# A change to a kernel

A Trainium2 kernel in Tile for eight cores. Each change is traced through the code before it is run; then its result is given, and at the end why.

## The inputs

From the reference program:

~~~python
kernel_name = 'mk_cond_seq_d1_seqx_r4_8a4a62'
~~~

The reference program's inputs, by name, type and shape, before any split over the cores:

~~~text
x: bfloat16 [16, 256, 256]
cond_1024: bfloat16 [16, 256]
L0_cond_adaln_mamba_w: bfloat16 [256, 768]
L0_cond_adaln_mamba_b: bfloat16 [768]
L0_cond_adaln_mlp_w: bfloat16 [256, 768]
L0_cond_adaln_mlp_b: bfloat16 [768]
L0_cond_mlp_w1: bfloat16 [256, 512]
L0_cond_mlp_w2: bfloat16 [256, 512]
L0_cond_mlp_w3: bfloat16 [512, 256]
L0_cond_fwd_in_w: bfloat16 [256, 1024]
L0_cond_fwd_xproj_w: bfloat16 [512, 640]
L0_cond_fwd_dt_bias: bfloat16 [512]
L0_cond_fwd_A_log: bfloat16 [512, 64]
L0_cond_fwd_D: bfloat16 [512]
L0_cond_fwd_out_w: bfloat16 [512, 256]
L0_cond_bwd_in_w: bfloat16 [256, 1024]
L0_cond_bwd_xproj_w: bfloat16 [512, 640]
L0_cond_bwd_dt_bias: bfloat16 [512]
L0_cond_bwd_A_log: bfloat16 [512, 64]
L0_cond_bwd_D: bfloat16 [512]
L0_cond_bwd_out_w: bfloat16 [512, 256]
~~~

## The kernel

This version passes the check below. Lines that stand in the diff are not repeated here, as marked.

~~~python
# ... lines 1 to 4 stand in the diff
ACTF = mybir.ActivationFunctionType
ENG = mybir.EngineType
EPS = 1e-5
PRE = "L0_cond_"
DIRS = ("fwd", "bwd")
# ... lines 10 to 16 stand in the diff
def kernel(tc, ins, outs):
# ... lines 18 to 27 stand in the diff
        ones = cp.tile([1, 128], BF, name="ones")
        nc.gpsimd.memset(IJ[:], 0.0)
        def diag(ap, n, base, step):
            nc.gpsimd.affine_select(out=ap, in_=ap, pattern=[[step, n]], compare_op=ALU.not_equal, fill=1.0, base=base, channel_multiplier=1)
        diag(IJ[:, 0, :], 128, 0, -1)
        diag(IJ[:, 1, 0:64], 64, -63, 1)
        diag(IJ[:, 1, 64:128], 64, -127, 1)
        diag(IJ[:, 2, 64:128], 64, 0, -1)
        diag(IJ[:, 2, 0:64], 64, -64, -1)
        nc.gpsimd.memset(M32[:], 0.0)
        for l in range(4):
            diag(M32[:], 32, -32 * l, -1)
        nc.gpsimd.memset(M64[:], 0.0)
# ... lines 41 to 51 stand in the diff
            dtX[d] = cp.tile([128, 8, L], BF, name=f"dtX_{d}")
            Ut[d] = cp.tile([128, 4, 512], BF, name=f"Ut_{d}")
# ... lines 54 to 65 stand in the diff
            rs = pool.tile([128, 4], F32, name=f"rs_{name}")
            xn = pool.tile([128, 4, 256], BF, name=f"xn_{name}")
            for k in range(4):
# ... lines 69 to 322 stand in the diff
        ):
            def tmisc():
                return ps2.tile([128, 512], F32, name="tmisc")
            w1 = tp.tile([128, 2, 512], BF, name="w1")
            w2 = tp.tile([128, 2, 512], BF, name="w2")
            w3 = tp.tile([128, 4, 256], BF, name="w3")
            nc.sync.dma_start(out=w1[:], in_=W["mlp_w1"].rearrange("(k p) n -> p k n", p=128))
            nc.sync.dma_start(out=w2[:], in_=W["mlp_w2"].rearrange("(k p) n -> p k n", p=128))
            nc.sync.dma_start(out=w3[:], in_=W["mlp_w3"].rearrange("(k p) n -> p k n", p=128))
            for f, d in enumerate(DIRS):
                yg[d] = tp.tile([128, 4, T], BF, name=f"yg_{d}")
                for tb in range(4):
                    ps = tmisc()
                    for dg in range(4):
                        o = ps[:, dg * 128:(dg + 1) * 128]
                        nc.tensor.matmul(o, lhsT=ysb[d][:, tb, dg * 128:(dg + 1) * 128], rhs=IJ[:, (2, 0)[f], :], start=True, stop=False)
                        nc.tensor.matmul(o, lhsT=dD[d][:, dg, :], rhs=xs[d][:, dg, tb * 128:(tb + 1) * 128], start=False, stop=True)
                    s = slice(tb * 128, (tb + 1) * 128)
                    nc.vector.tensor_tensor(out=yg[d][:, :, s], in0=ps[:].rearrange("p (g t) -> p g t", g=4), in1=sz[d][:, :, s], op=ALU.mult)
            ob = tp.tile([128, 4, 256], BF, name="ob")
            for k in range(4):
                ps = tmisc()
                for dg in range(4):
                    nc.tensor.matmul(ps[:, :256], lhsT=yg["bwd"][:, dg, k * 128:(k + 1) * 128], rhs=ow["bwd"][:, dg, :], start=(dg == 0), stop=(dg == 3))
                nc.vector.tensor_copy(out=ob[:, k, :], in_=ps[:, :256])
            x1 = tp.tile([128, 4, 256], F32, name="x1")
            for k in range(4):
                ps = tmisc()
                nc.tensor.matmul(ps[:, :256], lhsT=IJ[:, 1, :], rhs=ob[:, 3 - k, :], start=True, stop=False)
                for dg in range(4):
                    nc.tensor.matmul(ps[:, :256], lhsT=yg["fwd"][:, dg, k * 128:(k + 1) * 128], rhs=ow["fwd"][:, dg, :], start=False, stop=(dg == 3))
                nc.vector.tensor_tensor(out=x1[:, k, :], in0=ps[:, :256], in1=g1[:], op=ALU.mult)
                nc.vector.tensor_tensor(out=x1[:, k, :], in0=x1[:, k, :], in1=xt[:, k, :], op=ALU.add)
            xn2 = layernorm(tp, x1, "ln2")
            h2T = tp.tile([128, 2, 4, 128], BF, name="h2T")
            for dm in range(2):
                ps = tmisc()
                for tb in range(4):
                    nc.tensor.matmul(ps[:, tb * 128:(tb + 1) * 128], lhsT=xn2[:, tb, dm * 128:(dm + 1) * 128], rhs=IJ[:, 0, :], start=True, stop=True)
                for bp in range(2):
                    s = slice(bp * 64, bp * 64 + 64)
                    nc.vector.tensor_scalar(out=h2T[:, dm, :, s], in0=ps[:].rearrange("p (k t) -> p k t", k=4)[:, :, s], scalar1=m2[:, 2 + dm, bp:bp + 1], scalar2=m2[:, dm, bp:bp + 1], op0=ALU.mult, op1=ALU.add)
            gT = tp.tile([128, 4, T], BF, name="gT")
            for m in range(4):
                p1 = tmisc()
                for k in range(2):
                    nc.tensor.matmul(p1[:], lhsT=w1[:, k, m * 128:(m + 1) * 128], rhs=h2T[:, k].rearrange("p a b -> p (a b)"), start=(k == 0), stop=(k == 1))
                sg1 = tp.tile([128, T], BF, name="sg1", bufs=2)
                nc.scalar.activation(out=sg1[:], in_=p1[:], func=ACTF.Silu)
                p2 = tmisc()
                for k in range(2):
                    nc.tensor.matmul(p2[:], lhsT=w2[:, k, m * 128:(m + 1) * 128], rhs=h2T[:, k].rearrange("p a b -> p (a b)"), start=(k == 0), stop=(k == 1))
                nc.vector.tensor_tensor(out=gT[:, m, :], in0=p2[:], in1=sg1[:], op=ALU.mult)
            fin = tp.tile([128, 4, 256], BF, name="fin")
            for k in range(4):
                ps = tmisc()
                for m in range(4):
                    nc.tensor.matmul(ps[:, :256], lhsT=gT[:, m, k * 128:(k + 1) * 128], rhs=w3[:, m, :], start=(m == 0), stop=(m == 3))
                ft = tp.tile([128, 256], F32, name="ft", bufs=2)
                nc.vector.tensor_tensor(out=ft[:], in0=ps[:, :256], in1=g2[:], op=ALU.mult)
                nc.vector.tensor_tensor(out=fin[:, k, :], in0=ft[:], in1=x1[:, k, :], op=ALU.add)
            every = tp.tile([128, 8, 1024], BF, name="every")
            with tc.collective(replica_groups=[list(range(8))], shared_outs=[every[:]], sems=1) as cc:
                (recv,) = cc.sems
                cc.remote_dma_broadcast_einops(every[:], fin[:].rearrange("p k d -> p (k d)"), remote_sem=recv, repeat="R p f -> S p R f")
                cc.wait_inc(recv, 16, acquire=[every[:]])
            for r in range(8):
                for bp in range(2):
                    eng = (nc.sync, nc.scalar)[(r + bp) % 2]
                    eng.dma_start(out=out[2 * r + 1 - bp].rearrange("(k p) d -> p k d", p=64), in_=every[bp * 64:bp * 64 + 64, r, :].rearrange("p (k d) -> p k d", k=4))
~~~

## The check

Each version is built for the chip and then run in the instruction-level simulator with its race detector on. The run must end, and the outputs must be finite and agree with the reference within bounds. A version can fail by a data race, a semaphore race, a deadlock, NaN or inf, wrong values, a read of memory that it has not written, or a refusal by the build. The simulator fills memory that was never written with NaN and refuses most reads of bytes that still belong to an earlier tile. Tile gives a tile its slot at its first write; tiles of one tag take their slots in the order in which the code first writes them, while other ready work may be reordered; a deadlock over slots is found when the kernel is built. The race detector takes semaphore waits and drains, with what follows from them, as order. Queue order serves between TensorE's matmuls and transposes, except in the row-tile case below; on another engine it does not order a compute instruction's write after an earlier compute instruction's read, whatever the distance. It also counts as data races, when nothing orders them, two engines on one PSUM bank and 32-partition quadrant, reads included; two matmuls from different row tiles of one tiling mode into one bank and quadrant; and two Pool instructions in which different Q7 cores both read or both write the same 16 partitions, the cores being counted from each operand's start partition. A wait on an engine's compute instruction covers its earlier compute instructions. Most reads of SBUF or PSUM bytes last written under another tensor's name are refused, padding included.

## Change 1, to the kernel above

~~~diff
--- before.py
+++ after.py
@@ -1,4 +1,4 @@
-from concourse import bass, mybir
+from concourse import mybir
 BF = mybir.dt.bfloat16
 F32 = mybir.dt.float32
 ALU = mybir.AluOpType
@@ -10,7 +10,6 @@
 T = 512
 L = 256
 TC = 8
-NCH = L // TC
 def input_shard_spec():
     ax = ("core_a", "core_b", "hbm")
     return {"x": (ax, None, None), "cond_1024": (ax, None)}
@@ -18,10 +17,7 @@
     nc = tc.nc
     W = {k[len(PRE):]: v[:] for k, v in ins.items() if k.startswith(PRE)}
     x, cond, out = ins["x"][:], ins["cond_1024"][:], outs[0][:]
-    with (
-        tc.sbuf_pool(name="const", bufs=1) as cp,
-        tc.tile_pool(name="dram", bufs=1, space=bass.MemoryType.DRAM) as dp,
-    ):
+    with tc.sbuf_pool(name="const", bufs=1) as cp:
         IJ = cp.tile([128, 3, 128], BF, name="IJ")
         M32 = cp.tile([128, 32], BF, name="M32")
         M64 = cp.tile([128, 64], BF, name="M64")
@@ -41,11 +37,11 @@
         for l in range(2):
             diag(M64[:], 64, -64 * l, -1)
         nc.gpsimd.memset(ones[:], 1.0)
+        mhalf = cp.tile([128, 4], F32, name="mhalf")
+        nc.gpsimd.memset(mhalf[:], -0.5)
         xt = cp.tile([128, 4, 256], BF, name="xt")
-        for bp in range(2):
-            nc.sync.dma_start(out=xt[bp * 64:bp * 64 + 64], in_=x[1 - bp].rearrange("(k p) d -> p k d", p=64))
         ow, dD = {}, {}
-        xs, sz, dtX, Ut, Ax, dcb, yg, ysb, CT = {}, {}, {}, {}, {}, {}, {}, {}, {}
+        xs, sz, dtX, Ut, Ax, dcb, yg, ysb, CT, bc = {}, {}, {}, {}, {}, {}, {}, {}, {}, {}
         for d in DIRS:
             xs[d] = cp.tile([128, 4, T], BF, name=f"xs_{d}")
             sz[d] = cp.tile([128, 4, T], BF, name=f"sz_{d}")
@@ -54,12 +50,13 @@
             Ax[d] = cp.tile([128, 2, 8, 64], BF, name=f"Ax_{d}")
             dcb[d] = cp.tile([128, 4, 64], BF, name=f"dcb_{d}")
             CT[d] = cp.tile([128, L], BF, name=f"CT_{d}")
+            bc[d] = cp.tile([128, 4, 128], BF, name=f"bc_{d}")
             ysb[d] = cp.tile([128, 4, 512], BF, name=f"ysb_{d}")
-            nc.gpsimd.memset(Ax[d][:], 0.0)
+            dD[d] = cp.tile([128, 4, 128], BF, name=f"dD_{d}")
+            ow[d] = cp.tile([128, 4, 256], BF, name=f"ow_{d}")
         g1 = cp.tile([128, 256], F32, name="g1")
         g2 = cp.tile([128, 256], F32, name="g2")
         m2 = cp.tile([128, 4, 2], F32, name="m2")
-        bxd = dp.tile([2, 4, 2, 128, 32 * 64], BF, name="bxd")
         def layernorm(pool, src, name):
             st = pool.tile([128, 4, 6], F32, name=f"st_{name}")
             mv = pool.tile([128, 4, 2], F32, name=f"mv_{name}")
@@ -69,254 +66,347 @@
                 nc.vector.bn_stats(out=st[:, k, :], in_=src[:, k, :])
                 nc.vector.bn_aggr(out=mv[:, k, :], in_=st[:, k, :])
             nc.vector.tensor_scalar(out=rs[:], in0=mv[:, :, 1], scalar1=EPS, scalar2=None, op0=ALU.add)
-            nc.scalar.activation(out=rs[:], in_=rs[:], func=ACTF.Ln)
-            nc.scalar.activation(out=rs[:], in_=rs[:], func=ACTF.Exp, scale=-0.5)
+            nc.gpsimd.tensor_tensor(out=rs[:], in0=rs[:], in1=mhalf[:], op=ALU.pow)
             for k in range(4):
                 nc.vector.tensor_scalar(out=xn[:, k, :], in0=src[:, k, :], scalar1=mv[:, k, 0:1], scalar2=rs[:, k:k + 1], op0=ALU.subtract, op1=ALU.mult)
             return xn
+        CH = [2, 2, 4, 4, 4] + [TC] * (L // TC - 2)
+        CT0 = [sum(CH[:c]) for c in range(len(CH))]
+        CHUNK = [c for c, n in enumerate(CH) for _ in range(n)]
+        ORDER = [(c, f, g0, r) for c, n in enumerate(CH) for f in range(2) for g0 in range(0, 8, 16 // n) for r in range(2)]
+        Bx, E, A, Y, H, TMP, Cx = {}, {}, {}, {}, {}, {}, {}
         with (
-            tc.sbuf_pool(name="pre", bufs=1) as pp,
-            tc.psum_pool(name="psP", bufs=6) as ps0,
+            tc.sbuf_pool(name="early", bufs=1) as ep,
+            tc.psum_pool(name="psA", bufs=2) as psA,
+            tc.manual_schedule(engines={ENG.PE, ENG.DVE, ENG.Activation, ENG.Pool}),
         ):
-            def misc():
-                return ps0.tile([128, 512], F32, name="misc")
-            zero = pp.tile([128, 2048], BF, name="zero")
-            nc.vector.memset(zero[:], 0.0)
-            for di in range(2):
-                nc.gpsimd.dma_start(out=bxd[di].rearrange("a h p f -> p (a h) f"), in_=zero[:].unsqueeze(1).to_broadcast([128, 8, 2048]))
-            cT = pp.tile([128, 2, 2], BF, name="cT")
-            for k in range(2):
-                for bp in range(2):
-                    nc.scalar.dma_start(out=cT[:, k, bp:bp + 1], in_=cond[1 - bp, k * 128:(k + 1) * 128].unsqueeze(1))
-            adw, adb, inw, xpw, alog, dtb, Dk = {}, {}, {}, {}, {}, {}, {}
-            for s in ("mamba", "mlp"):
-                adw[s] = pp.tile([128, 2, 768], BF, name=f"adw_{s}")
-                nc.scalar.dma_start(out=adw[s][:], in_=W[f"adaln_{s}_w"].rearrange("(k p) n -> p k n", p=128))
-                adb[s] = pp.tile([1, 768], BF, name=f"adb_{s}")
-                nc.scalar.dma_start(out=adb[s][:], in_=W[f"adaln_{s}_b"].unsqueeze(0))
-            for d in DIRS:
-                inw[d] = pp.tile([128, 2, 1024], BF, name=f"inw_{d}")
-                nc.sync.dma_start(out=inw[d][:], in_=W[f"{d}_in_w"].rearrange("(k p) n -> p k n", p=128))
-                xpw[d] = pp.tile([128, 4, 640], BF, name=f"xpw_{d}")
-                nc.sync.dma_start(out=xpw[d][:], in_=W[f"{d}_xproj_w"].rearrange("(k p) n -> p k n", p=128))
-                alog[d] = pp.tile([128, 8, 64], BF, name=f"alog_{d}")
-                for r in range(2):
+            emitted = 0
+            def make_B(d, tb, h, lo, hi, eng):
+                if lo == 0:
+                    Bx[d, tb, h] = ep.tile([128, 32, 64], BF, name=f"Bx_{d}", bufs=2)
+                n = hi - lo
+                eng.tensor_tensor(out=Bx[d, tb, h][:, lo:hi], in0=bc[d][:, tb, 0:64].unsqueeze(1).to_broadcast([128, n, 64]), in1=M64[:, 32 * h + lo:32 * h + hi].unsqueeze(2).to_broadcast([128, n, 64]), op=ALU.mult)
+            def put_C(d, tb, h):
+                view = Cx[d, h][:].rearrange("p (t s) -> p t s", s=65)[:, :, 32 * h]
+                t0 = tb * 64 + h * 32
+                nc.gpsimd.tensor_copy(out=view, in_=CT[d][:, t0:t0 + 32])
+            def make_E(d, c, eng):
+                e = E[d, c] = ep.tile([128, 8, TC, 32], BF, name=f"E_{d}", bufs=2)
+                n, t0 = CH[c], CT0[c]
+                eng.tensor_tensor(out=e[:, :, 0:n], in0=dtX[d][:, :, t0:t0 + n].unsqueeze(3).to_broadcast([128, 8, n, 32]), in1=M32[:].unsqueeze(1).unsqueeze(1).to_broadcast([128, 8, n, 32]), op=ALU.mult)
+            def bank():
+                nonlocal emitted
+                if emitted >= len(ORDER):
+                    return
+                c, f, g0, r = ORDER[emitted]
+                emitted += 1
+                d, n = DIRS[f], CH[c]
+                G = 16 // n
+                if g0 == 0 and r == 0:
+                    A[d, c] = ep.tile([128, TC, 512], BF, name=f"A_{d}", bufs=3)
+                ag = psA.tile([128, 512], F32, name="arg")
+                R = slice(r * 64, r * 64 + 64)
+                for g in range(G):
                     for b in range(2):
-                        nc.scalar.dma_start(out=alog[d][(2 * r + b) * 32:(2 * r + b + 1) * 32], in_=W[f"{d}_A_log"].rearrange("(g r p) s -> r p g s", r=2, p=32)[r])
-                dtb[d] = pp.tile([128, 4], BF, name=f"dtb_{d}")
-                nc.scalar.dma_start(out=dtb[d][:], in_=W[f"{d}_dt_bias"].rearrange("(k p) -> p k", p=128))
-                Dk[d] = pp.tile([128, 4], BF, name=f"Dk_{d}")
-                nc.scalar.dma_start(out=Dk[d][:], in_=W[f"{d}_D"].rearrange("(k p) -> p k", p=128))
-                dD[d] = cp.tile([128, 4, 128], BF, name=f"dD_{d}")
-                ow[d] = cp.tile([128, 4, 256], BF, name=f"ow_{d}")
-                nc.sync.dma_start(out=ow[d][:], in_=W[f"{d}_out_w"].rearrange("(k p) n -> p k n", p=128))
-            def modvec(s, m):
+                        nc.tensor.matmul(ag[b * 64:b * 64 + 64, g * 32 * n:(g + 1) * 32 * n], lhsT=Ax[d][R, b, g0 + g, :], rhs=E[d, c][R, g0 + g, 0:n].rearrange("p t e -> p (t e)"), start=True, stop=True)
+                o = A[d, c][:, 0:n].rearrange("p t (g r e) -> p g t r e", g=8, r=2)[:, g0:g0 + G, :, r, :]
+                nc.scalar.activation(out=o, in_=ag[:].rearrange("p (g t e) -> p g t e", g=G, t=n), func=ACTF.Exp, scale=-1.0)
+                if g0 + G == 8 and r == 1 and c + 2 < len(CH):
+                    make_E(d, c + 2, nc.gpsimd)
+            with (
+                tc.sbuf_pool(name="pre", bufs=1) as pp,
+                tc.psum_pool(name="psP", bufs=6) as ps0,
+            ):
+                def misc():
+                    return ps0.tile([128, 512], F32, name="misc")
+                def load(eng, dst, src):
+                    eng.dma_start(out=dst, in_=src)
+                def kp(w):
+                    return w.rearrange("(k p) n -> p k n", p=128)
+                adw, inw, xpw, alog, dtb, Dk, adT, adr = {}, {}, {}, {}, {}, {}, {}, {}
+                c2 = pp.tile([2, 256], BF, name="c2")
+                for s in ("mamba", "mlp"):
+                    adw[s] = pp.tile([128, 2, 768], BF, name=f"adw_{s}")
+                    adT[s] = pp.tile([128, 4], BF, name=f"adT_{s}")
+                    adr[s] = pp.tile([1, 256], BF, name=f"adr_{s}")
+                for d in DIRS:
+                    inw[d] = pp.tile([128, 2, 1024], BF, name=f"inw_{d}")
+                    xpw[d] = pp.tile([128, 4, 640], BF, name=f"xpw_{d}")
+                    alog[d] = pp.tile([128, 4, 64], BF, name=f"alog_{d}")
+                    dtb[d] = pp.tile([128, 4], BF, name=f"dtb_{d}")
+                    Dk[d] = pp.tile([128, 4], BF, name=f"Dk_{d}")
+                load(nc.sync, xt[0:64], x[1].rearrange("(k p) d -> p k d", p=64))
+                load(nc.scalar, xt[64:128], x[0].rearrange("(k p) d -> p k d", p=64))
+                load(nc.scalar, c2[:], cond)
+                load(nc.sync, adw["mamba"][:], kp(W["adaln_mamba_w"]))
+                load(nc.scalar, adT["mamba"][:], W["adaln_mamba_b"][0:512].rearrange("(k p) -> p k", p=128))
+                for d in DIRS:
+                    load(nc.sync, alog[d][:], kp(W[f"{d}_A_log"]))
+                    load(nc.scalar, dtb[d][:], W[f"{d}_dt_bias"].rearrange("(k p) -> p k", p=128))
+                for d in DIRS:
+                    load(nc.sync, inw[d][:], kp(W[f"{d}_in_w"]))
+                for d in DIRS:
+                    load(nc.sync, xpw[d][:], kp(W[f"{d}_xproj_w"]))
+                for d in DIRS:
+                    load(nc.sync, Dk[d][:], W[f"{d}_D"].rearrange("(k p) -> p k", p=128))
+                load(nc.sync, adw["mlp"][:], kp(W["adaln_mlp_w"]))
+                load(nc.sync, adT["mlp"][:], W["adaln_mlp_b"][0:512].rearrange("(k p) -> p k", p=128))
+                for s in ("mamba", "mlp"):
+                    load(nc.sync, adr[s][:], W[f"adaln_{s}_b"][512:768].unsqueeze(0))
+                for d in DIRS:
+                    load(nc.sync, ow[d][:], kp(W[f"{d}_out_w"]))
+                wz = ysb["fwd"][:, 0, :]
+                nc.vector.memset(wz, 0.0)
                 ps = misc()
-                for c in range(4):
-                    o = ps[:, 2 * c:2 * c + 2]
-                    for k in range(2):
-                        nc.tensor.matmul(o, lhsT=adw[s][:, k, c * 128:(c + 1) * 128], rhs=cT[:, k, :], start=(k == 0), stop=False)
-                    nc.tensor.matmul(o, lhsT=adb[s][:, c * 128:(c + 1) * 128], rhs=ones[:, 0:2], start=False, stop=True)
-                pv = ps[:, 0:8].rearrange("p (c b) -> p c b", c=4)
-                nc.vector.tensor_copy(out=m[:, 0:2, :], in_=pv[:, 0:2, :])
-                nc.vector.tensor_scalar(out=m[:, 2:4, :], in0=pv[:, 2:4, :], scalar1=1.0, scalar2=None, op0=ALU.add)
-            cB = pp.tile([128, 2, 128], BF, name="cB")
-            def gate(s, g):
+                for _ in range(14):
+                    nc.tensor.matmul(ps[:], lhsT=ysb["fwd"][:, 0, 0:128], rhs=wz, start=True, stop=True)
+                S = pp.tile([128, 2, 2, 128], BF, name="S")
+                nc.gpsimd.memset(S[:], 0.0)
+                for jj in range(2):
+                    for b in range(2):
+                        nc.gpsimd.tensor_copy(out=S[:, jj, b, :].rearrange("p (r c e) -> p r c e", r=2, c=2)[:, :, b, :], in_=IJ[:, 0, jj * 64:jj * 64 + 64].rearrange("p (r e) -> p r e", r=2))
+                st = pp.tile([128, 4, 6], F32, name="st")
+                mv = pp.tile([128, 4, 2], F32, name="mv")
+                rs = pp.tile([128, 4], F32, name="rs")
+                xn = pp.tile([128, 4, 256], BF, name="xn")
+                for k in range(4):
+                    nc.vector.bn_stats(out=st[:, k, :], in_=xt[:, k, :])
+                    nc.vector.bn_aggr(out=mv[:, k, :], in_=st[:, k, :])
+                nc.vector.tensor_scalar(out=rs[:], in0=mv[:, :, 1], scalar1=EPS, scalar2=None, op0=ALU.add)
+                nc.gpsimd.tensor_tensor(out=rs[:], in0=rs[:], in1=mhalf[:], op=ALU.pow)
+                cT = pp.tile([128, 2, 2], BF, name="cT")
+                cB = pp.tile([128, 2, 2, 64], BF, name="cB")
                 ps = misc()
                 for k in range(2):
-                    nc.tensor.matmul(ps[:, :256], lhsT=cB[:, k, :], rhs=adw[s][:, k, 512:768], start=(k == 0), stop=False)
-                nc.tensor.matmul(ps[:, :256], lhsT=ones[:], rhs=adb[s][:, 512:768], start=False, stop=True)
-                nc.vector.tensor_copy(out=g[:], in_=ps[:, :256])
-            m1 = pp.tile([128, 4, 2], F32, name="m1")
-            modvec("mamba", m1)
-            xn = layernorm(pp, xt, "ln1")
-            hT = {d: pp.tile([128, 2, 4, 2, 64], BF, name=f"hT_{d}") for d in DIRS}
-            for tb in range(4):
-                for dm in range(2):
-                    ps = misc()
-                    nc.tensor.matmul(ps[:, :256], lhsT=xn[:, tb, dm * 128:(dm + 1) * 128], rhs=IJ[:, 0:2, :].rearrange("p a b -> p (a b)"), start=True, stop=True)
-                    for f, d in enumerate(DIRS):
-                        for bp in range(2):
-                            nc.vector.tensor_scalar(out=hT[d][:, dm, (tb, 3 - tb)[f], bp, :], in0=ps[:, f * 128 + bp * 64:f * 128 + bp * 64 + 64], scalar1=m1[:, 2 + dm, bp:bp + 1], scalar2=m1[:, dm, bp:bp + 1], op0=ALU.mult, op1=ALU.add)
-            for d in DIRS:
-                for m in range(8):
+                    nc.tensor.matmul(ps[:, 2 * k:2 * k + 2], lhsT=c2[:, k * 128:(k + 1) * 128], rhs=IJ[0:2, 2, 64:66], start=True, stop=True)
+                for bp in range(2):
+                    nc.vector.tensor_copy(out=cT[:, :, bp], in_=ps[:, 0:4].rearrange("p (k b) -> p k b", k=2)[:, :, 1 - bp])
+                def modvec(s, m):
+                    ps = misc()
+                    for c in range(4):
+                        o = ps[:, 2 * c:2 * c + 2]
+                        for k in range(2):
+                            nc.tensor.matmul(o, lhsT=adw[s][:, k, c * 128:(c + 1) * 128], rhs=cT[:, k, :], start=(k == 0), stop=(k == 1))
+                    pv = ps[:, 0:8].rearrange("p (c b) -> p c b", c=4)
+                    nc.vector.tensor_tensor(out=m[:], in0=pv, in1=adT[s][:].unsqueeze(2).to_broadcast([128, 4, 2]), op=ALU.add)
+                    nc.vector.tensor_scalar(out=m[:, 2:4, :], in0=m[:, 2:4, :], scalar1=1.0, scalar2=None, op0=ALU.add)
+                def gate(s, g):
+                    ps = misc()
+                    for k in range(2):
+                        nc.tensor.matmul(ps[:, :256], lhsT=cB[:, k].rearrange("p b i -> p (b i)"), rhs=adw[s][:, k, 512:768], start=(k == 0), stop=False)
+                    nc.tensor.matmul(ps[:, :256], lhsT=ones[:], rhs=adr[s][:], start=False, stop=True)
+                    nc.scalar.activation(out=g[:], in_=ps[:, :256], func=ACTF.Copy)
+                def inproj(d, m, silu):
                     ps = misc()
                     for k in range(2):
                         nc.tensor.matmul(ps[:], lhsT=inw[d][:, k, m * 128:(m + 1) * 128], rhs=hT[d][:, k].rearrange("p a b t -> p (a b t)"), start=(k == 0), stop=(k == 1))
-                    nc.scalar.activation(out=(xs if m < 4 else sz)[d][:, m % 4, :], in_=ps[:], func=ACTF.Silu)
-            for di, d in enumerate(DIRS):
-                u = pp.tile([128, 4, T], BF, name=f"u_{d}")
-                dt = pp.tile([128, 4, T], BF, name=f"dt_{d}")
-                for m in range(4):
+                    if silu:
+                        nc.scalar.activation(out=xs[d][:, m, :], in_=ps[:], func=ACTF.Silu)
+                    else:
+                        nc.vector.tensor_copy(out=sz[d][:, m - 4, :], in_=ps[:])
+                u = {d: pp.tile([128, 4, T], BF, name=f"u_{d}") for d in DIRS}
+                dt = {d: pp.tile([128, 4, T], BF, name=f"dt_{d}") for d in DIRS}
+                Ae = {d: pp.tile([128, 4, 64], BF, name=f"Ae_{d}") for d in DIRS}
+                def softplus(d, m):
                     ps = misc()
                     for k in range(4):
                         nc.tensor.matmul(ps[:], lhsT=xpw[d][:, k, m * 128:(m + 1) * 128], rhs=xs[d][:, k, :], start=(k == 0), stop=(k == 3))
-                    v = pp.tile([128, T], F32, name="v", bufs=2)
-                    nc.vector.tensor_scalar(out=v[:], in0=ps[:], scalar1=dtb[d][:, m:m + 1], scalar2=30.0, op0=ALU.add, op1=ALU.min)
-                    nc.scalar.activation(out=v[:], in_=v[:], func=ACTF.Exp)
-                    nc.scalar.activation(out=v[:], in_=v[:], func=ACTF.Ln, bias=1.0)
-                    nc.vector.scalar_tensor_tensor(out=dt[:, m, :], in0=ps[:], scalar=dtb[d][:, m:m + 1], in1=v[:], op0=ALU.add, op1=ALU.max)
-                    nc.vector.tensor_tensor(out=u[:, m, :], in0=dt[:, m, :], in1=xs[d][:, m, :], op=ALU.mult)
+                    nc.scalar.activation(out=dt[d][:, m, :], in_=ps[:], func=ACTF.Softplus, bias=dtbf[d][:, m:m + 1])
+                    nc.gpsimd.tensor_tensor(out=u[d][:, m, :], in0=dt[d][:, m, :], in1=xs[d][:, m, :], op=ALU.mult)
+                def permute(d, dg):
+                    ps = misc()
+                    tok = dt[d][:, dg, :].rearrange("p (k b i) -> p k b i", k=4, b=2)
                     for jj in range(2):
-                        for r in range(2):
-                            for b in range(2):
-                                nc.sync.dma_start(
-                                    out=dtX[d][(2 * r + b) * 32:(2 * r + b + 1) * 32, 2 * m + jj].rearrange("p (k i) -> p k i", k=4),
-                                    in_=dt[(2 * jj + r) * 32:(2 * jj + r + 1) * 32, m].rearrange("p (k b i) -> p k b i", k=4, b=2)[:, :, 1 - b, :])
-                bc = pp.tile([128, 4, 128], BF, name=f"bc_{d}")
-                ps = misc()
-                for tb in range(4):
-                    for k in range(4):
-                        nc.tensor.matmul(ps[:, tb * 128:(tb + 1) * 128], lhsT=xs[d][:, k, tb * 128:(tb + 1) * 128], rhs=xpw[d][:, k, 512:640], start=(k == 0), stop=(k == 3))
-                nc.vector.tensor_copy(out=bc[:].rearrange("p a b -> p (a b)"), in_=ps[:])
-                for bp in range(2):
+                        for b in range(2):
+                            nc.tensor.matmul(ps[:, jj * 256:(jj + 1) * 256], lhsT=S[:, jj, b, :], rhs=tok[:, :, 1 - b, :], start=(b == 0), stop=(b == 1))
+                    o = dtX[d][:, 2 * dg:2 * dg + 2, :].rearrange("p g t -> p (g t)")
+                    nc.vector.tensor_copy(out=o, in_=ps[:])
+                def spread_A(d):
+                    nc.scalar.activation(out=Ae[d][:], in_=alog[d][:], func=ACTF.Exp)
+                    for b in range(2):
+                        ps = misc()
+                        for jj in range(2):
+                            nc.tensor.matmul(ps[:, jj * 256:(jj + 1) * 256], lhsT=S[:, jj, b, :], rhs=Ae[d][:].rearrange("p g s -> p (g s)"), start=True, stop=True)
+                        nc.scalar.activation(out=Ax[d][:, b].rearrange("p (g j) s -> p j g s", j=2), in_=ps[:].rearrange("p (j g s) -> p j g s", j=2, g=4), func=ACTF.Copy)
+                def bc_tok(d):
+                    ps = misc()
+                    for tb in range(4):
+                        for k in range(4):
+                            nc.tensor.matmul(ps[:, tb * 128:(tb + 1) * 128], lhsT=xs[d][:, k, tb * 128:(tb + 1) * 128], rhs=xpw[d][:, k, 512:640], start=(k == 0), stop=(k == 3))
+                    nc.vector.tensor_copy(out=bc[d][:].rearrange("p a b -> p (a b)"), in_=ps[:])
+                def c_state(d):
+                    ps = misc()
+                    for b in range(2):
+                        for k in range(4):
+                            nc.tensor.matmul(ps[b * 64:(b + 1) * 64, 0:L], lhsT=xpw[d][:, k, 576:640], rhs=xs[d][:, k, :].rearrange("p (k b i) -> p k b i", k=4, b=2)[:, :, 1 - b, :], start=(k == 0), stop=(k == 3))
+                    nc.vector.tensor_copy(out=CT[d][:], in_=ps[:, 0:L])
+                def u_tok(d, tb, act=True):
+                    ps = misc()
+                    for m in range(4):
+                        nc.tensor.matmul(ps[:, m * 128:(m + 1) * 128], lhsT=u[d][:, m, tb * 128:(tb + 1) * 128], rhs=IJ[:, 0, :], start=True, stop=True)
+                    if act:
+                        nc.scalar.activation(out=Ut[d][:, tb, :], in_=ps[:], func=ACTF.Copy)
+                    else:
+                        nc.vector.tensor_copy(out=Ut[d][:, tb, :], in_=ps[:])
+                def cb_diag(d):
+                    prod = ysb[d][:, 1, :].bitcast(F32).rearrange("p (k s) -> p k s", k=4)
+                    cb = pp.tile([128, 4], F32, name="cb")
+                    nc.vector.tensor_tensor(out=prod, in0=bc[d][:, :, 0:64], in1=bc[d][:, :, 64:128], op=ALU.mult)
+                    nc.vector.tensor_reduce(out=cb[:], in_=prod, axis=mybir.AxisListType.X, op=ALU.add)
+                    nc.vector.tensor_tensor(out=dcb[d][:], in0=M64[:].unsqueeze(1).to_broadcast([128, 4, 64]), in1=cb[:].unsqueeze(2).to_broadcast([128, 4, 64]), op=ALU.mult)
+                for f, d in enumerate(DIRS):
+                    spread_A(d)
+                for d in DIRS:
                     for h in range(2):
-                        p0 = bp * 64 + h * 32
+                        Cx[d, h] = ep.tile([128, 32 * 65], BF, name=f"Cx_{d}{h}")
+                        nc.gpsimd.memset(Cx[d, h][:], 0.0)
+                m1 = pp.tile([128, 4, 2], F32, name="m1")
+                dtbf = {}
+                for d in DIRS:
+                    dtbf[d] = pp.tile([128, 4], F32, name=f"dtbf_{d}")
+                    nc.vector.tensor_copy(out=dtbf[d][:], in_=dtb[d][:])
+                modvec("mamba", m1)
+                hT = {d: pp.tile([128, 2, 4, 2, 64], BF, name=f"hT_{d}") for d in DIRS}
+                for k in range(4):
+                    nc.vector.tensor_scalar(out=xn[:, k, :], in0=xt[:, k, :], scalar1=mv[:, k, 0:1], scalar2=rs[:, k:k + 1], op0=ALU.subtract, op1=ALU.mult)
+                for f, d in enumerate(DIRS):
+                    for dm in range(2):
+                        ps = misc()
                         for tb in range(4):
-                            dst = bxd[di, tb, h, p0:p0 + 32, 0:64]
-                            dst = bass.AP(dst.tensor, dst.offset, [[32 * 64 + 64, 32], [1, 64]])
-                            nc.sync.dma_start(out=dst, in_=bc[p0:p0 + 32, tb, 0:64])
-                prod = pp.tile([128, 4, 64], F32, name="prod")
-                cb = pp.tile([128, 4], F32, name="cb")
-                nc.vector.tensor_tensor(out=prod[:], in0=bc[:, :, 0:64], in1=bc[:, :, 64:128], op=ALU.mult)
-                nc.vector.tensor_reduce(out=cb[:], in_=prod[:], axis=mybir.AxisListType.X, op=ALU.add)
-                for tb in range(4):
-                    nc.vector.tensor_scalar(out=dcb[d][:, tb, :], in0=M64[:], scalar1=cb[:, tb:tb + 1], scalar2=None, op0=ALU.mult)
-                ps = misc()
-                for b in range(2):
-                    for k in range(4):
-                        nc.tensor.matmul(ps[b * 64:(b + 1) * 64, 0:L], lhsT=xpw[d][:, k, 576:640], rhs=xs[d][:, k, :].rearrange("p (k b i) -> p k b i", k=4, b=2)[:, :, 1 - b, :], start=(k == 0), stop=(k == 3))
-                nc.vector.tensor_copy(out=CT[d][:], in_=ps[:, 0:L])
-                for tb in range(4):
-                    ps = misc()
+                            o = (tb, 3 - tb)[f]
+                            nc.tensor.matmul(ps[:, o * 128:(o + 1) * 128], lhsT=xn[:, tb, dm * 128:(dm + 1) * 128], rhs=IJ[:, f, :], start=True, stop=True)
+                        for bp in range(2):
+                            o = hT[d][:, dm, :, bp, :]
+                            i_ = ps[:].rearrange("p (k b i) -> p k b i", k=4, b=2)[:, :, bp, :]
+                            if bp == 0:
+                                nc.vector.tensor_scalar(out=o, in0=i_, scalar1=m1[:, 2 + dm, bp:bp + 1], scalar2=m1[:, dm, bp:bp + 1], op0=ALU.mult, op1=ALU.add)
+                            else:
+                                nc.scalar.activation(out=o, in_=i_, func=ACTF.Identity, scale=m1[:, 2 + dm, bp:bp + 1], bias=m1[:, dm, bp:bp + 1])
+                for d in DIRS:
                     for m in range(4):
-                        nc.tensor.matmul(ps[:, m * 128:(m + 1) * 128], lhsT=u[:, m, tb * 128:(tb + 1) * 128], rhs=IJ[:, 0, :], start=True, stop=True)
-                    nc.vector.tensor_copy(out=Ut[d][:, tb, :], in_=ps[:])
-                Ae = pp.tile([128, 8, 64], BF, name="Ae")
-                nc.scalar.activation(out=Ae[:], in_=alog[d][:], func=ACTF.Exp)
-                for r in range(2):
+                        inproj(d, m, True)
+                for m in range(4):
+                    softplus("fwd", m)
+                bc_tok("fwd")
+                for m in range(4):
+                    softplus("bwd", m)
+                    permute("fwd", m)
+                make_E("fwd", 0, nc.vector)
+                bc_tok("bwd")
+                for m in range(4):
+                    permute("bwd", m)
+                make_E("bwd", 0, nc.vector)
+                for _ in range(4):
+                    bank()
+                for d in DIRS:
+                    make_B(d, 0, 0, 0, 8, nc.vector)
+                    u_tok(d, 0, False)
+                for d in DIRS:
+                    c_state(d)
+                for d in DIRS:
+                    make_E(d, 1, nc.vector)
+                for _ in range(4):
+                    bank()
+                for d in DIRS:
+                    cb_diag(d)
+                for d in DIRS:
+                    make_B(d, 0, 0, 8, 32, nc.gpsimd)
+                    for h in range(2):
+                        put_C(d, 0, h)
+                for tb in range(1, 4):
+                    for d in DIRS:
+                        u_tok(d, tb, d == "fwd")
+                        bank()
+                for m in range(4, 8):
+                    for d in DIRS:
+                        inproj(d, m, False)
+                    if m < 6:
+                        bank()
+                nc.gpsimd.tensor_copy(out=cB[:], in_=cT[:].unsqueeze(3).to_broadcast([128, 2, 2, 64]))
+                gate("mamba", g1)
+                gate("mlp", g2)
+                modvec("mlp", m2)
+                for d in DIRS:
+                    make_B(d, 0, 1, 0, 32, nc.gpsimd)
+                    nc.gpsimd.tensor_tensor(out=dD[d][:], in0=IJ[:, 0:1, :].to_broadcast([128, 4, 128]), in1=Dk[d][:].unsqueeze(2).to_broadcast([128, 4, 128]), op=ALU.mult)
+            with (
+                tc.sbuf_pool(name="scan", bufs=1, reuse_waits="tile") as sp,
+                tc.psum_pool(name="psS", bufs=2, reuse_waits="tile") as ps1,
+            ):
+                def outer(d, t):
+                    H[d, t] = ps1.tile([128, 512], F32, name=f"H_{d}")
+                    tb, tt = divmod(t, 64)
+                    h, i = divmod(tt, 32)
                     for b in range(2):
-                        q = slice((2 * r + b) * 32, (2 * r + b + 1) * 32)
-                        nc.vector.tensor_copy(out=Ax[d][q, b], in_=Ae[q])
-                for dg in range(4):
-                    nc.vector.tensor_scalar(out=dD[d][:, dg, :], in0=IJ[:, 0, :], scalar1=Dk[d][:, dg:dg + 1], scalar2=None, op0=ALU.mult)
-            nc.vector.tensor_copy(out=cB[:].rearrange("p k (b i) -> p k b i", b=2), in_=cT[:].unsqueeze(3).to_broadcast([128, 2, 2, 64]))
-            gate("mamba", g1)
-            gate("mlp", g2)
-            modvec("mlp", m2)
-        with (
-            tc.sbuf_pool(name="scan", bufs=1, reuse_waits="tile") as sp,
-            tc.psum_pool(name="psS", bufs=2, reuse_waits="tile") as ps1,
-        ):
-            Cx = {}
-            for d in DIRS:
-                for h in range(2):
-                    Cx[d, h] = sp.tile([128, 32 * 65], BF, name=f"Cx_{d}{h}")
-                    nc.vector.memset(Cx[d, h][:], 0.0)
-            Bx, E, A, Y, H, TMP = {}, {}, {}, {}, {}, {}
-            def load_half(d, tb, h):
-                Bx[d, tb, h] = sp.tile([128, 32, 64], BF, name=f"Bx_{d}", bufs=2)
-                nc.sync.dma_start(out=Bx[d, tb, h][:].rearrange("p t s -> p (t s)"), in_=bxd[DIRS.index(d), tb, h])
-                view = Cx[d, h][:].rearrange("p (t s) -> p t s", s=65)[:, :, 32 * h]
-                t0 = tb * 64 + h * 32
-                nc.vector.tensor_copy(out=view, in_=CT[d][:, t0:t0 + 32])
-            def make_E(d, c):
-                e = sp.tile([128, 8, TC, 32], BF, name=f"E_{d}", bufs=2)
-                E[d, c] = e
-                eng = nc.vector if c == 0 else nc.gpsimd
-                eng.tensor_tensor(out=e[:], in0=dtX[d][:, :, c * TC:(c + 1) * TC].unsqueeze(3).to_broadcast([128, 8, TC, 32]), in1=M32[:].unsqueeze(1).unsqueeze(1).to_broadcast([128, 8, TC, 32]), op=ALU.mult)
-            def bank(k):
-                d = DIRS[k % 2]
-                c, j = divmod(k // 2, 8)
-                q, r = divmod(j, 2)
-                if c >= NCH:
-                    return
-                if j == 0:
-                    A[d, c] = sp.tile([128, TC, 512], BF, name=f"A_{d}", bufs=3)
-                ag = ps1.tile([128, 512], F32, name="arg")
-                R = slice(r * 64, r * 64 + 64)
-                for g in range(2):
-                    for b in range(2):
-                        nc.tensor.matmul(ag[b * 64:b * 64 + 64, g * 256:(g + 1) * 256], lhsT=Ax[d][R, b, 2 * q + g, :], rhs=E[d, c][R, 2 * q + g].rearrange("p t e -> p (t e)"), start=True, stop=True)
-                o = A[d, c][:].rearrange("p t (g r e) -> p g t r e", g=8, r=2)[:, 2 * q:2 * q + 2, :, r, :]
-                nc.scalar.activation(out=o, in_=ag[:].rearrange("p (g t e) -> p g t e", g=2, t=TC), func=ACTF.Exp, scale=-1.0)
-                if j == 7 and c + 2 < NCH:
-                    make_E(d, c + 2)
-            def outer(d, t):
-                H[d, t] = ps1.tile([128, 512], F32, name=f"H_{d}")
-                tb, tt = divmod(t, 64)
-                h, i = divmod(tt, 32)
-                for b in range(2):
-                    q = slice((1 - b) * 64, (1 - b) * 64 + 64)
-                    nc.tensor.matmul(H[d, t][b * 64:b * 64 + 64, :], lhsT=Bx[d, tb, h][q, i, :], rhs=Ut[d][q, tb, :], start=True, stop=(t == 0))
-            def cbterm(d, tb):
-                Y[d, tb] = ps1.tile([128, 512], F32, name=f"Y_{d}", bufs=1)
-                for b in range(2):
-                    q = slice((1 - b) * 64, (1 - b) * 64 + 64)
-                    p = b ^ (d == "bwd")
-                    nc.tensor.matmul(Y[d, tb][p * 64:p * 64 + 64, :], lhsT=dcb[d][q, tb, :], rhs=Ut[d][q, tb, :], start=True, stop=False)
-            def cterm(d, t):
-                tb, tt = divmod(t, 64)
-                h, i = divmod(tt, 32)
-                sw = d == "bwd"
-                if t > 0:
-                    for b in range(2):
-                        q = slice(b * 64, b * 64 + 64)
-                        p = b ^ sw
-                        nc.tensor.matmul(Y[d, tb][p * 64:p * 64 + 64, :], lhsT=Cx[d, h][q, i * 64:(i + 1) * 64], rhs=TMP.pop((d, t, b))[q, :], start=False, stop=(tt == 63))
-                if tt == 63:
-                    nc.scalar.activation(out=ysb[d][:, tb, :], in_=Y[d, tb][:], func=ACTF.Copy)
-                if tt % 32 == 31 and tb + 1 < 4:
-                    load_half(d, tb + 1, h)
-            LEAD = 28
-            with tc.manual_schedule(engines={ENG.PE, ENG.DVE, ENG.Activation, ENG.Pool}):
-                for d in DIRS:
-                    make_E(d, 0)
-                for d in DIRS:
-                    make_E(d, 1)
-                for d in DIRS:
-                    for h in range(2):
-                        load_half(d, 0, h)
-                for k in range(LEAD):
-                    bank(k)
-                pend = {d: [] for d in DIRS}
-                hold = {d: 3 for d in DIRS}
-                for d in DIRS:
-                    cbterm(d, 0)
-                    outer(d, 1)
-                    outer(d, 0)
-                def drain(d, n):
-                    if hold[d] > 0:
-                        hold[d] -= 1
-                        if hold[d] == 3 and pend[d]:
-                            cbterm(d, pend[d][0] // 64)
+                        q = slice((1 - b) * 64, (1 - b) * 64 + 64)
+                        nc.tensor.matmul(H[d, t][b * 64:b * 64 + 64, :], lhsT=Bx[d, tb, h][q, i, :], rhs=Ut[d][q, tb, :], start=True, stop=(t == 0))
+                def cbterm(tb):
+                    for f, d in enumerate(DIRS):
+                        Y[d, tb] = ps1.tile([128, 512], F32, name=f"Y_{d}", bufs=1)
+                        for b in range(2):
+                            q = slice((1 - b) * 64, (1 - b) * 64 + 64)
+                            p = b ^ f
+                            nc.tensor.matmul(Y[d, tb][p * 64:p * 64 + 64, :], lhsT=dcb[d][q, tb, :], rhs=Ut[d][q, tb, :], start=True, stop=False)
+                def cterm(t, b):
+                    tb, tt = divmod(t, 64)
+                    h, i = divmod(tt, 32)
+                    q = slice(b * 64, b * 64 + 64)
+                    for f, d in enumerate(DIRS):
+                        p = b ^ f
+                        nc.tensor.matmul(Y[d, tb][p * 64:p * 64 + 64, :], lhsT=Cx[d, h][q, i * 64:(i + 1) * 64], rhs=TMP[d, t][q, :], start=False, stop=(tt == 63))
+                    if b == 1:
                         return
-                    for _ in range(n):
-                        if not pend[d]:
+                    if tt == 63:
+                        for d in DIRS:
+                            nc.scalar.activation(out=ysb[d][:, tb, :], in_=Y[d, tb][:], func=ACTF.Copy)
+                    if tt % 32 == 31 and tb + 1 < 4:
+                        for d in DIRS:
+                            make_B(d, tb + 1, h, 0, 32, nc.gpsimd)
+                            put_C(d, tb + 1, h)
+                LEAD = 4
+                cbterm(0)
+                for t in (1, 0):
+                    for d in DIRS:
+                        outer(d, t)
+                pend = [(t, b) for t in range(1, L) for b in (1, 0)]
+                hold = 4
+                def drain(t):
+                    nonlocal hold
+                    if hold > 0:
+                        hold -= 1
+                        if hold == 4:
+                            cbterm(pend[0][0] // 64)
+                        return
+                    for _ in range(2 if pend and pend[0][0] < t - 1 else 1):
+                        if not pend or pend[0][0] >= t:
                             return
-                        t = pend[d].pop(0)
-                        cterm(d, t)
-                        if t % 64 == 63:
-                            hold[d] = 5
+                        ct, b = pend.pop(0)
+                        cterm(ct, b)
+                        if ct % 64 == 63 and b == 0:
+                            hold = 8
                             return
                 for t in range(1, L):
                     for f, d in enumerate(DIRS):
-                        tmp = sp.tile([128, 512], BF, name=f"tmp_{d}", bufs=10)
-                        c, i = divmod(t, TC)
+                        tmp = TMP[d, t] = sp.tile([128, 512], BF, name=f"tmp_{d}", bufs=8)
+                        c = CHUNK[t]
+                        i = t - CT0[c]
                         nc.vector.tensor_tensor(out=tmp[:], in0=H[d, t - 1][:], in1=A[d, c][:, i, :], op=ALU.mult)
-                        TMP[d, t, 0] = TMP[d, t, 1] = tmp
                         if t + 1 < L:
                             if t + 2 < L:
                                 outer(d, t + 1)
                             for b in range(2):
                                 q = slice(b * 64, b * 64 + 64)
                                 nc.tensor.matmul(H[d, t][q, :], lhsT=IJ[q, 0, b * 64:b * 64 + 64], rhs=tmp[q, :], start=False, stop=True)
-                        bank(LEAD + 2 * t + f - 2)
-                        drain(d, 2 if len(pend[d]) > 1 else 1)
-                        pend[d].append(t)
-                for _ in range(9):
-                    for d in DIRS:
-                        drain(d, 2)
+                        drain(t)
+                        nxt = CH[c + 1] if c + 1 < len(CH) else 0
+                        goal = 2 * (CT0[c] + CH[c]) + 2 * nxt * (2 * i + f + 1) // (2 * CH[c])
+                        for _ in range(2 if emitted < goal + LEAD else 1):
+                            if emitted < len(ORDER) and ORDER[emitted][0] <= CHUNK[t - 1] + 2:
+                                bank()
+                while pend:
+                    drain(L + 1)
+                for d in DIRS:
+                    nc.scalar.activation(out=sz[d][:], in_=sz[d][:], func=ACTF.Silu)
         with (
             tc.sbuf_pool(name="tail", bufs=1, reuse_waits="tile") as tp,
             tc.psum_pool(name="psT", bufs=6, reuse_waits="tile") as ps2,
~~~

### Trace

1. Inventory in diff order.
 - The `bass` import, `NCH` and the DRAM pool `bxd` go. `mhalf` and per-direction `bc`, `dD`, `ow` join `const`.
 - `layernorm` replaces Ln/Exp with `ALU.pow` on Pool.
 - A ragged chunk list `CH` drives new pool `early` (`Bx`, `E`, `A`, `Cx`) and PSUM pool `psA` (2 banks).
 - `pre` is rebuilt: `c2` matmul, warm-up matmuls, selection matrix `S`, Softplus, `make_B`.
 - `scan` keeps `tmp` (8 slots), `H`, `Y`; `drain` and `bank` get new pacing. `sz` gets Silu at the end.

2. Does SBUF fit? In bytes per partition, small tiles padded to 32:
 - const: 768+64+128+256+32+2048, plus 2 × 27648, plus 1024+1024+32 = 60672.
 - early: Bx 16384, E 16384, A 49152, Cx 16640 = 98560.
 - pre: adw 6144, adT 64, adr 1024, c2 512, inw 8192, xpw 10240, alog 1024, dtb and Dk 128, S 1024, st/mv/rs 160, xn 2048, cT 32, cB 512, u and dt 16384, Ae 1024, cb/m1/dtbf 128, hT 4096 = 52736.
 - Sum 211968. The Trainium skill's SBUF page gives about 208 KiB usable. It fits with about 850 to spare. PSUM is 2+6 banks in `pre`, then 2+4+2 in `scan`: eight both times.

3. Do the substitutions for the removed DMAs compute the same layout? `S[:, jj, b]` sends source row 64jj+32r+e to output row 64r+32b+e. The old copy put `dt[(2jj+r)*32..]` at `(2r+b)*32..`, with token half `1 - b`; the same. Two matmuls accumulate, each with zeros in the other b's columns. For `Ax`, group 2k+j is filled by `"p (g j) s -> p j g s"`, and unselected rows become zero, replacing the removed memset. Equal.

4. `make_B`: `M64[q, 32h+i]` is 1 where q mod 64 = 32h+i, so `Bx[q,i,:]` is the old DRAM diagonal. Elements 0:8 come from DVE and 8:32 from Pool; all 32 are written before `outer` reads. `c2` times `IJ[0:2, 2, 64:66]` uses a 2×2 identity, since `diag(IJ[:, 2, 64:128], 64, 0, -1)` marks p = i; the swap `1 - bp` follows. Bias `adT` is indexed (k p) like columns c*128. Values hold.

5. Could `E`'s two slots lock? CH begins 2,2,4,4,4, then thirty 8s: 16+240 = 256. The c=0 banks number four (n=2, G=8), and the second of each direction calls `make_E(d, 2)` before `make_E(d, 1)` is written. Slots: E0, E2, then E1 needs E0 free. E0's readers are the c=0 banks, already issued. E3 comes after the c=1 banks and takes E1's released slot. Even held behind E2, its readers (eight c=2 banks, calls 9 to 16 in `pre`) need nothing that Pool issues after E3. No cycle.

6. Are `A` chunks ready? 16 banks are emitted before the scan, covering t ≤ 7. At t=3, `CHUNK[2]+2` = 3 opens chunk 3: emitted goes 18, 20; t=4 gives 23; t=7 gives 29. Chunk 3 needs 24 by t=8: met. At t=11 it is 37, then two per call through t=15 to 53; chunk 5 needs 48 at t=16. Afterwards at least two per t, the consumption rate. The slot of A[c] belongs to c−3, whose last reader is issued before `CHUNK[t - 1] + 2` admits c. Fine.

7. `tmp` with 8 slots: at step 64, f=1, `cterm(63,0)` sets `hold = 8`. Steps 65 to 68 spend the eight calls; step 69 drains two per call. `tmp(72)` reuses 64, whose reads are issued at step 69. PE does not wait on that write earlier. `H` with order (1,0): outer(2) at step 1 needs H0's slot, read by `tmp(1)`; free-pool allocation supplies it, and the passing version's order per tag was identical, with the same live pair.

8. Do different row tiles meet in one bank and quadrant? `cbterm` uses rows `(1 - b)` into half p; `cterm` uses rows b into the same half. The Trainium skill's PSUM page says different row tiles must be synchronised by software. First trip: `tmp(1)` waits on outer(0), issued after `cbterm(0)`; PE's identity matmul waits on `tmp(1)`; `cterm(1)` follows at step 3. Later trips: `hold == 4` falls at step 66, f=1. `tmp(68)` waits on H[67]'s matmul, issued after cbterm; PE at step 68 waits on `tmp(68)`; `cterm(64)` is at step 69. A wait on a compute instruction covers its engine's earlier compute instructions, so the pair is ordered.

9. The same question for `H`: outer rows `(1 - b)`, identity rows b. outer(t+1) precedes the identity matmul on H[t] in PE order, and `tmp(t+1)` waits on that matmul before the identity on H[t+1] is issued. At the start, outer(0) comes after outer(1), so the wait covers both. In `arg`, one row tile r owns a bank and ACT's Exp read separates reuses.

10. `Y` has one slot: `cbterm(tb+1)` waits on ACT's copy to `ysb`, which depends only on earlier work. At t=255, `hold` becomes 8 but `pend` is empty, so `pend[0]` is never indexed. `make_B` and `put_C` for the next block are issued at cterm tt=31 and 63, long before t=64 and 96 need them; their overwrites follow reads that Tile tracks.

11. Unwritten or foreign bytes? `E` and `A` are written and read over 0:n only. `ysb["fwd"][:, 0]` is memset before warm-up. `ysb[:, 1]` as F32 is scratch under its own name, rewritten before the tail. `sz` is copied for m=4..7 of both directions, then Silu in place before use.

12. Engine legality: Pool operands are all SBUF and begin at partition 0, so Q7 cores keep their own partitions. DVE pairs of SBUF inputs start in quadrant 0; no DVE instruction takes two PSUM inputs. ACT takes Identity with F32 `[P,1]` scale and bias. Whether Softplus and Pool `pow` are accepted the Trainium skill does not say; nothing printed forbids them.

13. Weighing: the riskiest new access is `cterm` after `cbterm` on one `Y` quadrant from another row tile. It is closed by `if hold == 4:` with `hold = 8`, leaving a DVE round trip between. Remaining doubts are the small SBUF margin and Softplus. The forecast is a pass.

Verdict before the run: it passes the check (chance of passing: 80 in 100).

### Result

The version passed the check.

## Why change 1 passed

A near version deadlocked:

~~~text
concourse.bass_interp.DeadlockException: Deadlock detected!
Tile E_fwd_1072 (needed by I-1073, InstTensorTensor from kernel.py::96) is waiting for a slot of tag 'E_fwd' (without tag= or offset=, a tile's tag is its name) of pool 'early' (bufs=2); all of that tag's slots are held by E_fwd_674, E_fwd_794.
Tile A_fwd_958 (needed by I-964, InstActivation from kernel.py::113) is waiting for a slot of tag 'A_fwd' (without tag= or offset=, a tile's tag is its name) of pool 'early' (bufs=3); all of that tag's slots are held by A_fwd_519, A_fwd_637, A_fwd_735.
[cut]
~~~

From that version to this one:

~~~diff
--- before.py
+++ after.py
@@ -71,5 +71,5 @@
                 nc.vector.tensor_scalar(out=xn[:, k, :], in0=src[:, k, :], scalar1=mv[:, k, 0:1], scalar2=rs[:, k:k + 1], op0=ALU.subtract, op1=ALU.mult)
             return xn
-        CH = [2, 2, 4] + [TC] * (L // TC - 1)
+        CH = [2, 2, 4, 4, 4] + [TC] * (L // TC - 2)
         CT0 = [sum(CH[:c]) for c in range(len(CH))]
         CHUNK = [c for c, n in enumerate(CH) for _ in range(n)]
@@ -389,5 +389,6 @@
                     for f, d in enumerate(DIRS):
                         tmp = TMP[d, t] = sp.tile([128, 512], BF, name=f"tmp_{d}", bufs=8)
-                        c, i = divmod(t, TC)
+                        c = CHUNK[t]
+                        i = t - CT0[c]
                         nc.vector.tensor_tensor(out=tmp[:], in0=H[d, t - 1][:], in1=A[d, c][:, i, :], op=ALU.mult)
                         if t + 1 < L:
@@ -398,7 +399,8 @@
                                 nc.tensor.matmul(H[d, t][q, :], lhsT=IJ[q, 0, b * 64:b * 64 + 64], rhs=tmp[q, :], start=False, stop=True)
                         drain(t)
-                        need = 2 * CT0[min(CHUNK[t] + 1, len(CH) - 1)]
-                        for _ in range(2 if emitted < need + LEAD else 1):
-                            if emitted < len(ORDER) and ORDER[emitted][0] <= CHUNK[t] + 2:
+                        nxt = CH[c + 1] if c + 1 < len(CH) else 0
+                        goal = 2 * (CT0[c] + CH[c]) + 2 * nxt * (2 * i + f + 1) // (2 * CH[c])
+                        for _ in range(2 if emitted < goal + LEAD else 1):
+                            if emitted < len(ORDER) and ORDER[emitted][0] <= CHUNK[t - 1] + 2:
                                 bank()
                 while pend:
~~~

The scan is most easily broken where a step picks its slot of `A`, a tag with three slots per direction. `c = CHUNK[t]` and `i = t - CT0[c]` give each step the chunk that holds it. The gate `ORDER[emitted][0] <= CHUNK[t - 1] + 2` then opens chunk c only after the last reader of chunk c−3 has been issued.

The near version had ragged `CH` but read with `divmod(t, TC)`. Chunk 0 holds t = 0 and 1, yet steps 1 to 7 would read `A[d, 0]`. Sixteen banks before the scan fill chunks 0 to 2. At t=2 its gate `CHUNK[t] + 2` is 3, so `bank` opens chunk 3, which needs chunk 0's slot; readers t=3 to 7 still stand later in the code.

The message fits: `A_fwd_958`, chunk 3, waits while `A_fwd_519`, `A_fwd_637` and `A_fwd_735`, chunks 0 to 2, hold all three slots. ACT stops; PE fills the two `arg` banks at t=2 and stops at the next `bank` at t=3, so the later `tmp` writes that would free chunk 0 never come. `E_fwd_1072` likely follows, its slots awaiting those stalled bank matmuls.

The rule is the message's: a tile waits while every slot of its tag is held. The build of the near version gave no program.

The trace in hindsight. Step 6 decided it: its bank counts recompute (20 after t=3, 23 after t=4, 29, 37, 53), and its last line closes the `A` slots. It did not quote the new `c` and `i` lines, though step 11 relies on them.

One claim there is false: "Afterwards at least two per t". `ORDER` holds 4+4+24+480 = 512 banks; t=244 ends at 511, t=245 emits one, and later steps emit none. All chunks are written by then, so nothing follows from it.

Three smaller slips also change nothing. Step 1 says that `dD` and `ow` join `const`, but the version before already took them from `cp`; only `mhalf` and `bc` are new there, and `tmp` is cut from ten slots to 8. Step 4's split of `Bx` between DVE and Pool holds only for `make_B(d, 0, 0, ...)`; Pool writes every other `Bx` whole. Step 13 calls the `cterm` after `cbterm` access new, but the version before had the same row tiles; only its pacing is new.

The SBUF sum of 211968 and the hold timing (66, 69) recompute. The pass settles that the build and simulator accept Softplus, Pool `pow` and the SBUF sum. It does not settle the chip.

To carry over. When equal chunks become ragged, check that the reader's chunk and offset use the same table as the writer, and that a new chunk opens only after the last reader of the chunk whose slot it takes has been issued.
